# A change to a kernel

A Trainium2 kernel in raw Bass. Each change is traced through the code before it is run; then its result is given, and at the end why.

## The inputs

From the reference program:

~~~python
kernel_name = 'mk_gnn_preln_d4_gnn_r8_636a00'
~~~

The reference program's inputs, by name, type and shape:

~~~text
x: float32 [6250, 128]
src: int32 [106250]
dst: int32 [106250]
edge_attr3_4x1: float32 [106250, 4, 1]
edge_type_64: int32 [106250]
edge_weight1: float32 [106250, 1]
L0_gnn_W_self0: float32 [128, 128]
L0_gnn_W_neigh0: float32 [128, 128]
L0_gnn_b0: float32 [128]
L0_gnn_W_self1: float32 [128, 128]
L0_gnn_W_neigh1: float32 [128, 128]
L0_gnn_b1: float32 [128]
L0_gnn_W_self2: float32 [128, 128]
L0_gnn_W_neigh2: float32 [128, 128]
L0_gnn_b2: float32 [128]
L1_gnn_coeffs_t: float32 [3]
L1_gnn_lin_weight: float32 [3, 128, 128]
L1_gnn_lin_bias: float32 [3, 128]
L1_gnn_att_src: float32 [3, 1, 4, 32]
L1_gnn_att_dst: float32 [3, 1, 4, 32]
L3_gnn_weight: float32 [16, 128, 128]
L3_gnn_w_comp: float32 [64, 16]
L3_gnn_h_bias: float32 [128]
L3_gnn_loop_weight: float32 [128, 128]
~~~

## The kernel

This version passes the check below. Parts that the changes do not touch are left out, as marked.

~~~python
from contextlib import ExitStack
import concourse.bass as bass
from concourse import mybir
F32 = mybir.dt.float32
BF16 = mybir.dt.bfloat16
I32 = mybir.dt.int32
ALU = mybir.AluOpType
ACT = mybir.ActivationFunctionType
AX = mybir.AxisListType.X
P = 128
NODES = 6250
FEAT = 128
HEADS = 4
HC = FEAT // HEADS
EDGES = 106250
RELS = 64
BASES = 16
COEFS = 3
BLOCKS = -(-NODES // P)
LAST = NODES - (BLOCKS - 1) * P
ROWS = BLOCKS * P
EP = 125
EC = EDGES // EP
CT = 10
CHUNKS = EC // CT
CU = 5
CI = CHUNKS // CU
CB = CT * BLOCKS
SU = 10
SI = EC // SU
UNROLL = 16
HALF = UNROLL // 2
MAX_TILES = (EDGES + BLOCKS * (P - 1)) // P
TILES = -(-MAX_TILES // UNROLL) * UNROLL
ITERS = TILES // UNROLL
RING = 4
W = 8
AUX = FEAT + HEADS
GB = 7
# ... lines 40 to 44 left out
assert EP * EC == EDGES and CI * CU * CT == EC and SI * SU == EC and GB * GI == BLOCKS
assert TILES % 8 == 0 and TILES // 8 <= P and CB <= 512
PASSES = ["sage0 F", "sage1 F", "sage2 F", "peak F", "share F", "gat F",
          "rk0 F", "rk0 R", "rk1 F", "rk1 R", "rk2 F", "rk2 R", "rk3 F", "rk3 R", "rel F"]
GATHERED = [p for p in PASSES if p != "share F"]
# ... lines 50 to 55 stand in the diff
    with ExitStack() as ctx:
        def sb(name, shape, dt=F32):
            return ctx.enter_context(nc.sbuf_tensor(name, shape, dt))
        def sem(name):
# ... lines 60 to 66 left out
        list_dram = {"F": dram("list_f", (P * TILES, W)), "R": dram("list_r", (P * TILES, W))}
        block_dram = {"F": dram("block_f", (TILES,), I32), "R": dram("block_r", (TILES,), I32)}
        X = sb("X", [P, BLOCKS, FEAT])
        H = sb("H", [P, BLOCKS, FEAT])
        work = sb("work", [P, BLOCKS * (FEAT + AUX)])
        K = work[:, 0:BLOCKS * FEAT].rearrange("p (b f) -> p b f", f=FEAT)
        ACC = work[:, BLOCKS * FEAT:].rearrange("p (b f) -> p b f", f=AUX)
        lists = {"F": sb("list_F", [P, TILES, W]), "R": sb("list_R", [P, TILES, W])}
        other = {"F": sb("other_F", [P, TILES]), "R": sb("other_R", [P, TILES])}
        block_of = {"F": sb("block_F", [1, TILES], I32), "R": sb("block_R", [1, TILES], I32)}
        rows = sb("rows", [P, UNROLL, AUX])
# ... lines 78 to 87 stand in the diff
        ones = sb("ones", [P, P], BF16)
        zeros = sb("zeros", [P, 512], BF16)
        w_pair = sb("w_pair", [P, 6, FEAT])
        bias = sb("bias", [P, 5, FEAT])
        a_src = sb("a_src", [P, FEAT])
        a_dst = sb("a_dst", [P, FEAT])
# ... lines 94 to 99 left out
        PEAK = sb("PEAK", [P, BLOCKS, HEADS])
        ADM = sb("ADM", [P, BLOCKS, 2 * HEADS])
        REC = sb("REC", [P, BLOCKS, HEADS])
        peak_tile = sb("peak_tile", [P, HEADS])
        turned_a = sb("turned_a", [P, GB, P])
        turned_b = sb("turned_b", [P, GB, P])
# ... lines 106 to 117 stand in the diff
        bases_sb = work[0:BASES, RELS * FEAT:RELS * FEAT + 4096].rearrange("b (i o) -> b i o", o=32)
        def place(at, n, dt=F32, p=EP):
            v = work[0:p, at:at + n]
            return v if dt == F32 else v.bitcast(dt)
        src_i, dst_i, type_i = (place(EC * k, EC, I32) for k in range(3))
        norm_f = place(EC * 3, EC)
        attr_f = place(EC * 4, EC * HEADS)
        hi_f = {"F": place(EC * 8, EC), "R": place(EC * 9, EC)}
# ... lines 126 to 145 stand in the diff
        x_loaded = sem("x_loaded")
        iotas = sem("iotas")
        consts = sem("consts")
# ... lines 149 to 154 left out
        blocks_ready = sem("blocks_ready")
        blocks_written = sem("blocks_written")
        blocks_loaded = sem("blocks_loaded")
        records_ready = sem("records_ready")
        staged = sem("staged")
        scattered = [sem(f"scattered{s}") for s in range(SU)]
        list_loaded = sem("list_loaded")
        step = sem("step")
# ... lines 163 to 168 left out
        tile_members = sem("tile_members")
        tile_scaled = sem("tile_scaled")
        summed = sem("summed")
        added = sem("added")
        diag_ready = sem("diag_ready")
        turned = sem("turned")
        turned_copied = sem("turned_copied")
# ... lines 176 to 195 left out
        go = sem("go")
# ... lines 197 to 209 left out
        def _(sp):
            for view, arr in ((src_i, src), (dst_i, dst), (type_i, edge_type)):
                sp.dma_start(view, arr.rearrange("(p c) -> p c", p=EP)).then_inc(raw_loaded, 16)
            sp.dma_start(norm_f, edge_weight.rearrange("(p c) o -> p (c o)", p=EP)).then_inc(raw_loaded, 16)
            sp.dma_start(attr_f, edge_attr.rearrange("(p c) h o -> p (c h o)", p=EP)).then_inc(raw_loaded, 16)
            sp.wait_ge(pads_ready, 2)
            for key in "FR":
                sp.dma_start(list_dram[key].rearrange("(p t) w -> p (t w)", p=P),
                             lists[key][:, :, :].rearrange("p t w -> p (t w)")).then_inc(pads_written, 16)
            sp.dma_start(X[:, 0:BLOCKS - 1, :], x[0:(BLOCKS - 1) * P, :].rearrange("(b p) f -> p b f", p=P)).then_inc(x_loaded, 16)
            sp.dma_start(X[0:LAST, BLOCKS - 1, :], x[(BLOCKS - 1) * P:NODES, :]).then_inc(x_loaded, 16)
            for k, key in enumerate("FR"):
                sp.wait_ge(blocks_ready, k + 1)
# ... lines 223 to 231 stand in the diff
            for name in TABLES:
                sp.wait_ge(table_ready, n + 1)
                rows_of = ACC[:, :, 0:FEAT] if name in ("rk1", "rk2", "rk3") else H[:, :, :]
                sp.dma_start(table.rearrange("(b p) f -> p b f", p=P), rows_of).then_inc(table_written, 16)
                n += 1
                if name == "gat":
# ... lines 238 to 243 stand in the diff
                else:
                    sp.wait_ge(rel_copied, 4 * q)
                sp.dma_start(bases_sb, rel_weight[:, :, q * 32:(q + 1) * 32]).then_inc(bases_loaded, 16)
            rel_rows = rel_table.rearrange("(b p r) f -> p b (r f)", p=P, r=RELS)
            for q in range(4):
                if q < 3:
                    sp.wait_ge(rel_staged, q + 1)
                    sp.dma_start(rel_rows[:, 0, q * SQ:(q + 1) * SQ], stage[:, q, :]).then_inc(rel_written[q], 16)
            sp.wait_ge(rel_staged, 4)
            sp.dma_start(rel_rows[:, 0, 3 * SQ:], stage[:, 0, :]).then_inc(rel_written[0], 16)
            with sp.Fori(0, (BLOCKS - 1) // 3) as i:
                for n in range(12):
                    sp.wait_ge(rel_staged, i * 12 + (5 + n))
                    sp.dma_start(rel_rows[:, bass.ds(i * 3 + (1 + n // 4), 1), (n % 4) * SQ:(n % 4 + 1) * SQ],
                                 stage[:, (n + 1) % 3, :]).then_inc(rel_written[(n + 1) % 3], 16)
            sp.wait_ge(result_ready, 1)
            sp.dma_start(out[0:(BLOCKS - 1) * P, :].rearrange("(b p) f -> p b f", p=P), X[:, 0:BLOCKS - 1, :]).then_inc(written, 16)
            sp.dma_start(out[(BLOCKS - 1) * P:NODES, :], X[0:LAST, BLOCKS - 1, :]).then_inc(written, 16)
            sp.wait_ge(written, 32)
        @block.gpsimd
        def _(pool):
# ... lines 265 to 279 stand in the diff
                with pool.Fori(0, ITERS) as i:
                    for s in range(UNROLL):
                        if s % HALF == 0:
                            pool.wait_ge(index_ready, i * 2 + (n0 // HALF + s // HALF + 1))
                            pool.sem_inc(go, 1)
                        pool.wait_ge(summed, i * UNROLL + (m0 + s + 1))
# ... lines 286 to 291 stand in the diff
                    table_at(pool, stage_name)
                    gathers(name, table, FEAT)
                elif stage_name == "peak":
                    pool.wait_ge(table_written, 16 * 5)
                    gathers(name, peak_table, HEADS)
                else:
# ... lines 298 to 303 stand in the diff
            loads += [(w_loop[:, :], loop_weight), (w_comp_t[:, :], w_comp.rearrange("r b -> b r")),
                      (coef[:, :], coeffs.partition_broadcast(P)), (bias[:, 4, :], h_bias.partition_broadcast(P))]
            loads += [(bias[:, n, :], b.partition_broadcast(P)) for n, b in enumerate((b0, b1, b2))]
            loads += [(turned_a[:, 0:COEFS, :], lin_weight.rearrange("b o i -> o b i")),
                      (turned_a[:, 3:3 + COEFS, :], lin_bias.rearrange("b o -> (b o)").partition_broadcast(P)),
                      (turned_b[:, 0:COEFS, :], att_src.rearrange("b q h c -> (b q h c)").partition_broadcast(P)),
                      (turned_b[:, 3:3 + COEFS, :], att_dst.rearrange("b q h c -> (b q h c)").partition_broadcast(P))]
# ... lines 311 to 333 stand in the diff
                key = name[-1]
                with act.Fori(0, ITERS) as i:
                    for h in range(2):
                        act.wait_ge(summed, i * UNROLL + (n0 + (h + 1) * HALF))
                        act.sem_inc(go, 1)
                        nc.scalar.copy(index[:, h * HALF:(h + 1) * HALF],
                                       lists[key][:, bass.ds(i * UNROLL + h * HALF, HALF), word]).then_inc(index_ready, 1)
# ... lines 341 to 343 left out
            def peak_pass():
                n0, g0 = tiles_before(PASSES, "peak F"), tiles_before(GATHERED, "peak F")
                def refill(i_from, h):
                    act.wait_ge(summed, i_from * UNROLL + (n0 + UNROLL + (h + 1) * HALF))
                    act.sem_inc(go, 1)
                    nc.scalar.copy(index[:, h * HALF:(h + 1) * HALF],
                                   lists["F"][:, bass.ds(i_from * UNROLL + UNROLL + h * HALF, HALF), 0]).then_inc(index_ready, 1)
# ... lines 351 to 360 stand in the diff
                                   lists["F"][:, h * HALF:(h + 1) * HALF, 0]).then_inc(index_ready, 1)
                with act.Fori(0, ITERS - 1) as i:
                    for s in range(UNROLL):
# ... lines 364 to 366 left out
                    refill(i, 1)
                for s in range(UNROLL):
                    diagonals(ITERS - 1, s)
# ... lines 370 to 384 stand in the diff
                    act.wait_ge(peak_consts, 1)
                    peak_pass()
                elif name == "share F":
                    share_pass()
                else:
                    if name == "rk0 F":
# ... lines 391 to 396 stand in the diff
                self.dve, self.n, self.reg, self.per = dve, 0, None, 0
            def __call__(self, ins, wait=True):
                self.n += 1
                ins.then_inc(step, 1)
                if wait:
                    self.dve.wait_ge(step, self.n if self.reg is None else self.reg * self.per + self.n)
            def enter(self, reg, per):
                self.reg, self.per, self.n0 = reg, per, self.n
# ... lines 405 to 409 left out
        def _(dve):
            v = nc.vector
            def move(into, of):
                return v.tensor_scalar(into, of, 1.0, None, ALU.mult)
            st = Steps(dve)
            dve.sem_inc(chunk_ranked, 2)
            dve.sem_inc(added, RING)
# ... lines 417 to 422 stand in the diff
            v.tensor_scalar(earlier[:, :], iota[:, :], part[:, 0:1], None, ALU.is_gt).then_inc(consts, 1)
            v.memset(ones[:, :], 1.0).then_inc(consts, 1)
            v.memset(zeros[:, :], 0.0).then_inc(consts, 1)
            st(v.memset(rows[:, :, :], 1.0), False)
            st(v.memset(X[:, BLOCKS - 1, :], 0.0), False)
            for key in "FR":
                st(v.memset(lists[key][:, :, :], 0.0))
                v.memset(lists[key][:, :, 2], -1.0).then_inc(pads_ready, 1)
# ... lines 431 to 444 left out
            def members(key, i, t, m0):
                dve.wait_ge(chunk_summed, i * CU + (m0 + t + 1))
                hi = hi_f[key][:, bass.ds(i * CU * CT + t * CT, CT)].unsqueeze(2).to_broadcast([EP, CT, BLOCKS])
                v.tensor_tensor(member_bf[:, t, :].rearrange("p (c b) -> p c b", b=BLOCKS), hi,
                                iota[0:EP, 0:BLOCKS].unsqueeze(1).to_broadcast([EP, CT, BLOCKS]),
                                ALU.is_equal).then_inc(chunk_members, 1)
            for k, key in enumerate("FR"):
# ... lines 452 to 476 left out
                with dve.Fori(0, CI) as i:
# ... lines 478 to 480 left out
                    for t in range(CU):
                        dve.wait_ge(chunk_summed, i * CU + (m0 + t + 1 + CU))
# ... lines 483 to 486 left out
                        dve.sem_inc(go, 1)
                        st(v.tensor_reduce(pos_f[:, bass.ds(i * CU * CT + t * CT, CT)], rank3, AX, ALU.add), False)
                        v.tensor_tensor(carry, carry, ps[:, 3 + t % 3, 0:BLOCKS], ALU.add).then_inc(chunk_ranked, 1)
                        dve.wait_ge(chunk_ranked, i * CU + (k * CHUNKS + t + 1 + 2))
# ... lines 491 to 494 left out
                v.scalar_tensor_tensor(out=to_row[key], in0=key_t, scalar=float(TILES), in1=to_row[key],
                                       op0=ALU.mult, op1=ALU.add).then_inc(records_ready, 1)
                dve.wait_ge(records_ready, k + 1)
            dve.wait_ge(weights_loaded, 16 * 17)
            for into, of in ((bias[:, 3, :], turned_a[:, 3:6, :]), (a_src[:, :], turned_b[:, 0:3, :]),
                             (a_dst[:, :], turned_b[:, 3:6, :]), (mean[:, 0, :], turned_a[:, 0:3, :])):
                st(v.tensor_scalar(into, of[:, 0, :], coef[:, 0:1], None, ALU.mult))
                for n in range(1, COEFS):
                    ins = v.scalar_tensor_tensor(out=into, in0=of[:, n, :], scalar=coef[:, n:n + 1], in1=into, op0=ALU.mult, op1=ALU.add)
                    if n == COEFS - 1:
                        ins.then_inc(gat_mixed, 1)
                    else:
                        st(ins)
# ... lines 508 to 527 stand in the diff
                st(v.tensor_tensor(K, H[:, :, :], H[:, :, :], ALU.mult))
                st(v.tensor_reduce(stat[:, 1, :], K, AX, ALU.add))
                v.tensor_scalar(stat[:, 1, :], stat[:, 1, :], 1.0 / FEAT, LN_EPS, ALU.mult, ALU.add).then_inc(variance, 1)
                dve.wait_ge(root, k + 1)
                st(v.reciprocal(stat[:, 3, :], stat[:, 2, :]))
                st(v.tensor_tensor(H[:, :, :], H[:, :, :], wide(stat[:, 3, :]), ALU.mult))
            def relu_to_table():
                v.tensor_scalar(H[:, :, :], H[:, :, :], 0.0, None, ALU.max).then_inc(table_ready, 1)
            def block_sums(name, width=FEAT, weights=None, aux=None, scale_by_weight=False):
                key = name[-1]
                n0, g0, a0 = tiles_before(PASSES, name), tiles_before(GATHERED, name), tiles_before(ACCUMULATED, name)
                with dve.Fori(0, ITERS) as i:
                    st.enter(i, (1 if weights == "attr" else 0) + (UNROLL if aux else 0))
                    blk = blocks_of_body(mybir.EngineType.DVE, key, i)
# ... lines 542 to 544 left out
                    for s in range(UNROLL + 2):
                        if s < UNROLL:
                            dve.wait_ge(summed, i * UNROLL + (n0 + s + UNROLL - RING + 1))
                            node = lists[key][:, bass.ds(i * UNROLL + s, 1), 2]
                            if scale_by_weight:
                                v.tensor_scalar(onehot[:, s % RING, :], iota[:, :], node, lists[key][:, bass.ds(i * UNROLL + s, 1), 7],
                                                ALU.is_equal, ALU.mult).then_inc(tile_members, 1)
                            else:
                                v.tensor_scalar(onehot[:, s % RING, :], iota[:, :], node, None, ALU.is_equal).then_inc(tile_members, 1)
                            if weights:
# ... lines 555 to 559 left out
                                v.tensor_tensor(scaled[:, s % RING, 0:FEAT].rearrange("p (h c) -> p h c", c=HC),
                                                rows[:, s, 0:FEAT].rearrange("p (h c) -> p h c", c=HC),
                                                w.unsqueeze(2).to_broadcast([P, HEADS, HC]), ALU.mult).then_inc(tile_scaled, 1)
                        if s >= 2:
                            q = s - 2
                            dve.wait_ge(summed, i * UNROLL + (n0 + q + UNROLL + 1))
                            dve.wait_ge(added, i * UNROLL + (a0 + q + RING))
                            at = ACC[:, bass.ds(blk[q], 1), 0:width].rearrange("p b f -> p (b f)")
                            v.tensor_tensor(at, at, ps[:, q % RING, 0:width], ALU.add).then_inc(added, 1)
                    st.leave(ITERS)
                dve.wait_ge(added, a0 + TILES + RING)
            def dense(k):
                pair = k < 3
                with dve.Fori(0, GI) as i:
# ... lines 574 to 576 left out
                    if pair:
                        st(hold, False)
                        v.tensor_tensor(mean[:, :, :], ACC[:, bass.ds(i * GB, GB), 0:FEAT],
                                        rdeg[:, bass.ds(i * GB, GB)].unsqueeze(2).to_broadcast([P, GB, FEAT]), ALU.mult).then_inc(dense_in, 1)
# ... lines 581 to 583 left out
                    ins = v.tensor_copy(turned_a[:, :, :].rearrange("p g f -> p (g f)"), ps[:, 0:2, :].rearrange("p k f -> p (k f)")[:, 0:GB * P])
                    if pair:
                        st(ins, False)
                        ins = v.tensor_copy(turned_b[:, :, :].rearrange("p g f -> p (g f)"), ps[:, 2:4, :].rearrange("p k f -> p (k f)")[:, 0:GB * P])
                    ins.then_inc(dense_copied, 1)
                    dve.wait_ge(dense_out, i + c)
                    hv = H[:, bass.ds(i * GB, GB), :]
                    st(v.tensor_tensor(hv, ps[:, 4:6, :].rearrange("p k f -> p (k f)")[:, 0:GB * P].rearrange("p (g f) -> p g f", f=FEAT),
                                       bias[:, k, :].unsqueeze(1).to_broadcast([P, GB, FEAT]), ALU.add))
                    if k < 2:
# ... lines 594 to 601 stand in the diff
                if k == 0:
                    st(v.tensor_scalar(rdeg[:, :], ACC[:, :, FEAT], 1.0, None, ALU.max))
                    st(v.reciprocal(rdeg[:, :], rdeg[:, :]))
                dve.wait_ge(table_written, 16 * (k + 1))
# ... lines 606 to 612 left out
            for vec, into in ((a_src, PEAK[:, :, :]), (a_dst, ADM[:, :, 0:HEADS])):
                st(v.tensor_tensor(K, H[:, :, :], vec[:, :].unsqueeze(1).to_broadcast([P, BLOCKS, FEAT]), ALU.mult))
                st(v.tensor_reduce(into, K.rearrange("p b (h c) -> p b h c", c=HC), AX, ALU.add))
            v.memset(peak_tile[:, 0:1], 0.0).then_inc(table_ready, 1)
            v.memset(peak_tile[:, 1:2], 0.0).then_inc(table_ready, 1)
            dve.wait_ge(table_ready, 5)
            st(v.memset(ADM[:, :, HEADS:], -BIG))
# ... lines 620 to 637 stand in the diff
                        at = ADM[:, bass.ds(blk[q], 1), HEADS:].rearrange("p b h -> p (b h)")
                        v.tensor_tensor(at, at, peak_tile[:, :], ALU.max).then_inc(added, 1)
                st.leave(ITERS)
            dve.wait_ge(added, a0 + TILES + RING)
            dve.wait_ge(table_written, 16 * 5)
            st(v.tensor_tensor(PEAK[:, :, :], ADM[:, :, HEADS:], ADM[:, :, 0:HEADS], ALU.add))
            st(v.scalar_tensor_tensor(out=ADM[:, :, HEADS:], in0=PEAK[:, :, :], scalar=SLOPE, in1=PEAK[:, :, :], op0=ALU.mult, op1=ALU.max))
# ... lines 645 to 654 stand in the diff
                dve.wait_ge(shares_exp, i + 1)
                st(v.tensor_tensor(alpha16[:, 0, :, :], share[:, bass.ds(i * UNROLL, UNROLL), :], adm16[:, :, 0:HEADS], ALU.add))
                st(v.scalar_tensor_tensor(out=alpha16[:, 1, :, :], in0=alpha16[:, 0, :, :], scalar=SLOPE, in1=alpha16[:, 0, :, :], op0=ALU.mult, op1=ALU.max))
                v.tensor_tensor(alpha16[:, 1, :, :], alpha16[:, 1, :, :], adm16[:, :, HEADS:], ALU.subtract).then_inc(shares_raw, 1)
# ... lines 659 to 670 left out
            st(v.tensor_tensor(X[:, :, :], X[:, :, :], H[:, :, :], ALU.add))
            for k in range(4):
                if k:
# ... lines 674 to 679 stand in the diff
                    st(v.tensor_scalar(REC[:, :, :], ACC[:, :, FEAT:AUX], TINY, None, ALU.max))
                    st(v.reciprocal(REC[:, :, :], REC[:, :, :]))
                for h in range(HEADS):
                    part_of = ACC[:, :, h * HC:(h + 1) * HC]
                    st(v.tensor_tensor(part_of, part_of, REC[:, :, h].unsqueeze(2).to_broadcast([P, BLOCKS, HC]), ALU.mult), h == HEADS - 1)
                st(v.scalar_tensor_tensor(out=X[:, :, :], in0=A, scalar=(0.125, 0.375, 0.375, 0.125)[k], in1=X[:, :, :], op0=ALU.mult, op1=ALU.add))
                if k == 0:
                    st(v.tensor_copy(K, A))
                    v.scalar_tensor_tensor(out=A, in0=A, scalar=1.0 / 3.0, in1=H[:, :, :], op0=ALU.mult, op1=ALU.add).then_inc(table_ready, 1)
                elif k == 1:
                    st(v.scalar_tensor_tensor(out=A, in0=K, scalar=-1.0 / 3.0, in1=A, op0=ALU.mult, op1=ALU.add))
                    st(v.scalar_tensor_tensor(out=K, in0=K, scalar=2.0 / 3.0, in1=A, op0=ALU.mult, op1=ALU.subtract))
                    v.tensor_tensor(A, A, H[:, :, :], ALU.add).then_inc(table_ready, 1)
                elif k == 2:
                    st(v.tensor_tensor(A, A, K, ALU.add))
                    v.tensor_tensor(A, A, H[:, :, :], ALU.add).then_inc(table_ready, 1)
            norm_relu(3)
            v.tensor_scalar(H[:, :, :], H[:, :, :], 0.0, None, ALU.max).then_inc(bases_free, 1)
            dve.wait_ge(bases_free, 1)
            with dve.Fori(0, GI) as i:
                st.enter(i, 0)
                move(held[:, :, :], H[:, bass.ds(i * GB, GB), :]).then_inc(dense_in, 1)
                dve.wait_ge(dense_turned, i + (7 * 4 + 1))
                move(H[:, bass.ds(i * GB, GB), :], ps[:, 0:2, :].rearrange("p k f -> p (k f)")[:, 0:GB * P].rearrange("p (g f) -> p g f", f=P)).then_inc(dense_copied, 1)
                st.leave(GI)
            for g in range(FEAT // 8):
                dve.wait_ge(rel_mixed, g + 1)
                v.tensor_copy(W_REL.rearrange("p (r o) -> p o r", o=FEAT)[:, g * 8:(g + 1) * 8, :],
                              ps[:, 6 + g % 2, :].rearrange("p (o r) -> p o r", r=RELS)).then_inc(rel_copied, 1)
            v.tensor_copy(held[:, 0, :], H[:, 0, :]).then_inc(block_held, 1)
            for u in range(4):
# ... lines 711 to 713 left out
                v.tensor_copy(stage[:, u % 3, :], ps[:, 4 * (u % 2):4 * (u % 2) + 4, :].rearrange("p k f -> p (k f)")).then_inc(rel_staged, 1)
            with dve.Fori(0, (BLOCKS - 1) // 3) as i:
                move(held[:, 0:3, :], H[:, bass.ds(i * 3 + 1, 3), :]).then_inc(block_held, 1)
                for n in range(12):
                    dve.wait_ge(rel_product, i * 12 + (5 + n))
                    dve.wait_ge(rel_written[(n + 1) % 3], i * 64 + 16 * ((4 + n) // 3))
                    v.tensor_copy(stage[:, (n + 1) % 3, :], ps[:, 4 * (n % 2):4 * (n % 2) + 4, :].rearrange("p k f -> p (k f)")).then_inc(rel_staged, 1)
            st(v.memset(ACC, 0.0))
            block_sums("rel F", scale_by_weight=True)
            with dve.Fori(0, GI) as i:
                st.enter(i, 3)
                move(held[:, :, :], H[:, bass.ds(i * GB, GB), :]).then_inc(dense_in, 1)
# ... lines 726 to 731 left out
                st.leave(GI)
            v.memset(peak_tile[:, :], 0.0).then_inc(result_ready, 1)
        @block.tensor
        def _(pe):
# ... lines 736 to 741 stand in the diff
                with pe.Fori(0, CI) as i:
                    for t in range(CU):
                        pe.wait_ge(chunk_members, i * CU + (2 * k * CHUNKS + t + 1))
                        mm(ps[:, 6, 0:CB], ones[0:EP, :], member_bf[:, t, :], start=False, stop=False, skip_group_check=True).then_inc(chunk_summed, 1)
                mm(ps[:, 6, 0:CB], ones[0:EP, :], zeros[0:EP, 0:CB], start=False, stop=True).then_inc(counts_closed, 1)
                with pe.Fori(0, CI) as i:
                    for t in range(CU):
                        pe.wait_ge(chunk_members, i * CU + ((2 * k + 1) * CHUNKS + t + 1))
                        pe.wait_ge(chunk_ranked, i * CU + (k * CHUNKS + t + 1))
# ... lines 751 to 758 left out
                        for c in range(CT):
                            ins = mm(total, ones[0:EP, :], member_bf[:, t, c * BLOCKS:(c + 1) * BLOCKS], start=(c == 0), stop=(c == CT - 1))
                        ins.then_inc(chunk_summed, 1)
            pe.wait_ge(gat_mixed, 4)
            tr(ps[:, 7, 0:FEAT], mean[:, 0, :], ident[:, :]).then_inc(gat_turned, 1)
            def block_sums(name, width=FEAT, weighted=False):
                n0, g0, a0 = tiles_before(PASSES, name), tiles_before(GATHERED, name), tiles_before(ACCUMULATED, name)
                with pe.Fori(0, ITERS) as i:
                    for s in range(UNROLL):
                        pe.wait_ge(tile_members, i * UNROLL + (n0 + s + 1))
# ... lines 769 to 775 left out
                        mm(ps[:, s % RING, 0:width], onehot[:, s % RING, :], right, start=True, stop=True).then_inc(summed, 1)
            def turn(dst_bank, of, j):
                return tr(ps[:, dst_bank + j // 4, (j % 4) * P:(j % 4 + 1) * P], of, ident[:, :])
            def dense(k):
                pair = k < 3
                with pe.Fori(0, GI) as i:
                    pe.wait_ge(dense_in, i + (7 * k + 1))
                    for j in range(GB):
                        ins = turn(0, held[:, j, :], j)
                        if pair:
                            ins = turn(2, mean[:, j, :], j)
                    ins.then_inc(dense_turned, 1)
                    pe.wait_ge(dense_copied, i + (7 * k + 1))
                    for j in range(GB):
                        o = ps[:, 4 + j // 4, (j % 4) * P:(j % 4 + 1) * P]
                        ins = mm(o, turned_a[:, j, :], w_pair[:, 2 * k, :] if pair else w_gat[:, :], start=True, stop=not pair)
                        if pair:
                            ins = mm(o, turned_b[:, j, :], w_pair[:, 2 * k + 1, :], start=False, stop=True)
                    ins.then_inc(dense_out, 1)
# ... lines 795 to 799 left out
            n0, a0 = tiles_before(PASSES, "peak F"), tiles_before(ACCUMULATED, "peak F")
            with pe.Fori(0, ITERS) as i:
                for s in range(UNROLL):
                    o = ps[:, s % RING, :]
                    pe.wait_ge(tile_members, i * UNROLL + (n0 + s + 1))
# ... lines 805 to 825 stand in the diff
                    block_sums(f"rk{k} {key}", AUX if k == 0 else FEAT, True)
            with pe.Fori(0, GI) as i:
                pe.wait_ge(dense_in, i + (7 * 4 + 1))
                pe.wait_ge(dense_copied, i + 7 * 4)
                for j in range(GB):
                    ins = turn(0, held[:, j, :], j)
                ins.then_inc(dense_turned, 1)
            for g in range(FEAT // 8):
# ... lines 834 to 836 left out
                for o in range(8):
                    ins = mm(ps[:, 6 + g % 2, o * RELS:(o + 1) * RELS], bases_sb[:, :, (g % 4) * 8 + o], w_comp_t[:, :], start=True, stop=True)
                ins.then_inc(rel_mixed, 1)
            pe.wait_ge(dense_copied, 7 * 5)
            pe.wait_ge(rel_copied, FEAT // 8)
            def product(n):
                q = n % 4
                for c in range(4):
                    ins = mm(ps[:, 4 * (n % 2) + c, :], held[:, n // 4, :],
                             W_REL[:, (4 * q + c) * 512:(4 * q + c + 1) * 512], start=True, stop=True)
                ins.then_inc(rel_product, 1)
# ... lines 848 to 858 left out
            with pe.Fori(0, GI) as i:
                pe.wait_ge(dense_in, i + (7 * 5 + 1))
                for j in range(GB):
                    ins = mm(ps[:, 4 + j // 4, (j % 4) * P:(j % 4 + 1) * P], held[:, j, :],
# ... lines 863 to 883 left out
~~~

## The check

Each version is built for the chip and then run in the instruction-level simulator with its race detector on. The run must end, and the outputs must be finite and agree with the reference within bounds. A version can fail by a data race, a semaphore race, a deadlock, NaN or inf, wrong values, a read of memory that it has not written, or a refusal by the build. The simulator fills memory that was never written with NaN and refuses most reads of bytes that still belong to an earlier tile. The race detector takes semaphore waits and drains, with what follows from them, as order. Queue order serves between TensorE's matmuls and transposes, except in the row-tile case below; on another engine it does not order a compute instruction's write after an earlier compute instruction's read, whatever the distance. It also counts as data races, when nothing orders them, two engines on one PSUM bank and 32-partition quadrant, reads included; two matmuls from different row tiles of one tiling mode into one bank and quadrant; and two Pool instructions in which different Q7 cores both read or both write the same 16 partitions, the cores being counted from each operand's start partition. A wait on an engine's compute instruction covers its earlier compute instructions. Most reads of SBUF or PSUM bytes last written under another tensor's name are refused, padding included.

## Change 1, to the kernel above

~~~diff
--- before.py
+++ after.py
@@ -50,6 +50,7 @@
 ACCUMULATED = [p for p in PASSES if p not in ("share F",)]
 WEIGHTED = [p for p in PASSES if p[:3] in ("gat", "rk0", "rk1", "rk2", "rk3")]
 TABLES = ["sage0", "sage1", "sage2", "gat", "rk0", "rk1", "rk2", "rk3"]
+PAUSES = {"sage0 F": 12, "sage1 F": 12, "sage2 F": 24, "peak F": 29, "gat F": 8}
 def gnn_kernel(nc, x, src, dst, edge_attr, edge_type, edge_weight, W_self0, W_neigh0, b0, W_self1,
                W_neigh1, b1, W_self2, W_neigh2, b2, coeffs, lin_weight, lin_bias, att_src, att_dst,
                rel_weight, w_comp, h_bias, loop_weight, out):
@@ -78,10 +79,13 @@
         scaled = sb("scaled", [P, RING, AUX])
         onehot = sb("onehot", [P, RING, P])
         index = sb("index", [P, UNROLL], I32)
+        record = sb("record", [EP, SU, W])
+        target = sb("target", [EP, SU], I32)
         share16 = sb("share16", [P, UNROLL, HEADS])
         iota_i = sb("iota_i", [P, P], I32)
         part_i = sb("part_i", [P, 1], I32)
         iota = sb("iota", [P, P])
+        iota_bf = sb("iota_bf", [P, P], BF16)
         part = sb("part", [P, 1])
         ident = sb("ident", [P, P])
         earlier = sb("earlier", [P, P], BF16)
@@ -106,12 +110,15 @@
         mean = sb("mean", [P, GB, P])
         held = rows[:, :, :].rearrange("p s f -> p (s f)")[:, 0:GB * P].rearrange("p (g f) -> p g f", f=P)
         share = work[:, 0:TILES * HEADS].rearrange("p (t h) -> p t h", h=HEADS)
-        diag = work[:, BLOCKS * FEAT:BLOCKS * FEAT + 2 * HEADS * P].rearrange("p (s h e) -> p s h e", s=2, h=HEADS)
-        absent = work[:, BLOCKS * FEAT + 2 * HEADS * P:BLOCKS * FEAT + 2 * HEADS * P + RING * P // 2].bitcast(BF16).rearrange("p (s e) -> p s e", s=RING)
-        never = work[:, BLOCKS * FEAT + 2048:BLOCKS * FEAT + 2048 + P // 2].bitcast(BF16)
-        member = work[:, BLOCKS * FEAT + 2560:BLOCKS * FEAT + 2560 + RING * P].rearrange("p (s e) -> p s e", s=RING)
-        adm16 = work[:, BLOCKS * FEAT + 3200:BLOCKS * FEAT + 3200 + UNROLL * 2 * HEADS].rearrange("p (t h) -> p t h", h=2 * HEADS)
-        alpha16 = work[:, BLOCKS * FEAT + 3400:BLOCKS * FEAT + 3400 + 2 * UNROLL * HEADS].rearrange("p (s t h) -> p s t h", s=2, h=HEADS)
+        scratch = work[:, BLOCKS * FEAT:]
+        diag = scratch[:, 0:RING * HEADS * P].rearrange("p (s h e) -> p s h e", s=RING, h=HEADS)
+        absent = scratch[:, 2048:2048 + RING * P // 2].bitcast(BF16).rearrange("p (s e) -> p s e", s=RING)
+        never = scratch[:, 2304:2304 + P // 2].bitcast(BF16)
+        adm16 = scratch[:, 3200:3200 + UNROLL * 2 * HEADS].rearrange("p (t h) -> p t h", h=2 * HEADS)
+        alpha16 = scratch[:, 3400:3400 + 2 * UNROLL * HEADS].rearrange("p (s t h) -> p s t h", s=2, h=HEADS)
+        hflat = H[:, :, :].rearrange("p b f -> p (b f)")
+        onehot4 = hflat[:, 0:2 * RING * P].rearrange("p (s t e) -> p s t e", s=2, t=RING)
+        member4 = hflat[:, 2 * RING * P:4 * RING * P].rearrange("p (s t e) -> p s t e", s=2, t=RING)
         W_REL = work[:, 0:RELS * FEAT]
         SQ = 4 * 512
         stage = lists["R"][:, :, :].rearrange("p t w -> p (t w)")[:, 0:3 * SQ].rearrange("p (s n) -> p s n", s=3)
@@ -126,20 +133,17 @@
         key_t = place(EC * 10, EC, I32)
         pos_f = place(EC * 11, EC)
         self_f = place(EC * 12, EC)
-        hflat = H[:, :, :].rearrange("p b f -> p (b f)")
-        to_row = {"F": hflat[0:EP, 0:EC].bitcast(I32), "R": hflat[0:EP, EC:2 * EC].bitcast(I32)}
-        member_bf = hflat[0:EP, 2 * EC:2 * EC + CU * CB // 2].bitcast(BF16).rearrange("p (s n) -> p s n", s=CU)
-        rank_t = hflat[0:EP, 3600:3600 + CB]
-        carry = hflat[:, 4100:4100 + BLOCKS]
-        small = hflat[:, 4150:4150 + 8 * BLOCKS].rearrange("p (k b) -> p k b", k=8)
-        small_i = hflat[:, 4550:4550 + BLOCKS].bitcast(I32)
-        tile_no_i = hflat[:, 4600:4608].bitcast(I32)
-        tile_no = hflat[:, 4608:4616]
-        tile_blk = hflat[:, 4616:4624]
-        tile_blk_i = hflat[:, 4624:4632].bitcast(I32)
-        tile_cmp = hflat[:, 4640:4640 + 8 * BLOCKS].rearrange("p (t b) -> p t b", b=BLOCKS)
-        record = hflat[0:EP, 5100:5100 + SU * W].rearrange("p (t w) -> p t w", w=W)
-        row16 = hflat[0:EP, 5200:5200 + SU].bitcast(I32)
+        to_row = {"F": place(0, EC, I32), "R": other["R"][0:EP, 0:EC].bitcast(I32)}
+        member_bf = work[0:EP, 900:900 + CU * CB // 2].bitcast(BF16).rearrange("p (s n) -> p s n", s=CU)
+        rank_t = work[0:EP, 2200:2200 + CB]
+        carry = work[:, 2700:2700 + BLOCKS]
+        small = work[:, 2750:2750 + 5 * BLOCKS].rearrange("p (k b) -> p k b", k=5)
+        small_i = work[:, 3150:3150 + BLOCKS].bitcast(I32)
+        tile_no_i = work[:, 11060:11068].bitcast(I32)
+        tile_no = work[:, 11068:11076]
+        tile_blk = work[:, 11076:11084]
+        tile_blk_i = work[:, 11084:11092].bitcast(I32)
+        tile_cmp = work[:, 11100:11100 + 8 * BLOCKS].rearrange("p (t b) -> p t b", b=BLOCKS)
         ps = ctx.enter_context(nc.psum_tensor("ps", [P, 8, 512], F32))
         raw_loaded = sem("raw_loaded")
         weights_loaded = sem("weights_loaded")
@@ -223,9 +227,9 @@
                 sp.dma_start(block_dram[key].rearrange("(p j) -> p j", j=8), tile_blk_i[0:TILES // 8, :]).then_inc(blocks_written, 16)
                 sp.wait_ge(blocks_written, 16 * (k + 1))
                 sp.dma_start(block_of[key][:, :], block_dram[key].rearrange("(o t) -> o t", o=1)).then_inc(blocks_loaded, 16)
-            for k, key in enumerate("FR"):
-                for s in range(SU):
-                    sp.wait_ge(scattered[s], 16 * SI * (k + 1))
+            def load_list(k, key):
+                for q in range(SU):
+                    sp.wait_ge(scattered[q], 16 * SI * (k + 1))
                 sp.dma_start(lists[key][:, :, :].rearrange("p t w -> p (t w)"),
                              list_dram[key].rearrange("(p t) w -> p (t w)", p=P)).then_inc(list_loaded, 16)
             n = 0
@@ -238,6 +242,10 @@
                     sp.wait_ge(table_ready, n + 1)
                     sp.dma_start(peak_table.rearrange("(b p) h -> p b h", p=P), PEAK[:, :, :]).then_inc(table_written, 16)
                     n += 1
+                if name == "sage0":
+                    load_list(0, "F")
+                if name == "rk0":
+                    load_list(1, "R")
             for q in range(4):
                 if q == 0:
                     sp.wait_ge(bases_free, 1)
@@ -265,15 +273,28 @@
             nc.gpsimd.iota(iota_i[:, :], pattern=[[1, P]], base=0, channel_multiplier=0).then_inc(iotas, 1)
             nc.gpsimd.iota(part_i[:, :], pattern=[[0, 1]], base=0, channel_multiplier=1).then_inc(iotas, 1)
             nc.gpsimd.iota(tile_no_i, pattern=[[1, 8]], base=0, channel_multiplier=8).then_inc(iotas, 1)
+            def scatters(k, key, i, first=False):
+                half = SU // 2
+                for h in range(2):
+                    a = h * half
+                    if not first:
+                        for q in range(a, a + half):
+                            pool.wait_ge(scattered[q], i * 16 + 16 * SI * k)
+                            pool.sem_inc(go, 1)
+                    c = slice(a, a + half) if first else bass.ds(i * SU + a, half)
+                    nc.gpsimd.tensor_copy(target[:, a:a + half], to_row[key][:, c]).then_inc(staged, 1)
+                    nc.gpsimd.tensor_copy(record[:, a:a + half, :], lists[key][0:EP, c, :]).then_inc(staged, 1)
+                    pool.wait_ge(staged, 2 * h + 2 if first else i * 4 + (4 * SI * k + 2 * h + 2))
+                    if not first:
+                        pool.sem_inc(go, 1)
+                    for q in range(a, a + half):
+                        pool.indirect_dma_start(out=list_dram[key], out_offset=bass.IndirectOffsetOnAxis(ap=target[:, q:q + 1], axis=0),
+                                                in_=record[:, q, :], in_offset=None).then_inc(scattered[q], 16)
             pool.wait_ge(pads_written, 32)
-            for k, key in enumerate("FR"):
-                with pool.Fori(0, SI) as i:
-                    for s in range(SU):
-                        if s % (SU // 2) == 0:
-                            pool.wait_ge(staged, i * 4 + (4 * SI * k + 2 + 2 * (s // (SU // 2))))
-                            pool.sem_inc(go, 1)
-                        pool.indirect_dma_start(out=list_dram[key], out_offset=bass.IndirectOffsetOnAxis(ap=row16[:, s:s + 1], axis=0),
-                                                in_=record[:, s, :], in_offset=None).then_inc(scattered[s], 16)
+            pool.wait_ge(records_ready, 1)
+            scatters(0, "F", 0, first=True)
+            with pool.Fori(1, SI) as i:
+                scatters(0, "F", i)
             def gathers(name, from_table, columns):
                 n0 = tiles_before(GATHERED, name)
                 m0 = tiles_before(PASSES, name)
@@ -286,6 +307,7 @@
                         pool.sem_inc(go, 1)
                         pool.indirect_dma_start(out=rows[:, s, 0:columns], out_offset=None, in_=from_table,
                                                 in_offset=bass.IndirectOffsetOnAxis(ap=index[:, s:s + 1], axis=0)).then_inc(landed[s], 16)
+            done = 0
             for name in GATHERED:
                 stage_name = name.split()[0]
                 if stage_name in TABLES:
@@ -298,6 +320,12 @@
                     for s in range(3):
                         pool.wait_ge(rel_written[s], 16 * len([n for n in range(4 * BLOCKS) if n % 3 == s]))
                     gathers(name, rel_table, FEAT)
+                if name in PAUSES:
+                    pool.wait_ge(records_ready, 2)
+                    with pool.Fori(done, done + PAUSES[name]) as i:
+                        scatters(1, "R", i)
+                    done += PAUSES[name]
+            assert done == SI
         @block.scalar
         def _(act):
             loads = [(w_pair[:, n, :], w) for n, w in enumerate((W_self0, W_neigh0, W_self1, W_neigh1, W_self2, W_neigh2))]
@@ -311,23 +339,6 @@
             for view, arr in loads:
                 act.dma_start(view, arr).then_inc(weights_loaded, 16)
             act.sem_inc(shares_exp, 1)
-            for k, key in enumerate("FR"):
-                act.wait_ge(records_ready, k + 1)
-                for s in range(SU):
-                    if k:
-                        act.wait_ge(scattered[s], 16 * SI)
-                for h in range(2):
-                    a, b = h * SU // 2, (h + 1) * SU // 2
-                    nc.scalar.copy(row16[:, a:b], to_row[key][:, a:b]).then_inc(staged, 1)
-                    nc.scalar.copy(record[:, a:b, :], lists[key][0:EP, a:b, :]).then_inc(staged, 1)
-                with act.Fori(1, SI) as i:
-                    for h in range(2):
-                        a, n = h * SU // 2, SU // 2
-                        for s in range(a, a + n):
-                            act.wait_ge(scattered[s], i * 16 + 16 * SI * k)
-                            act.sem_inc(go, 1)
-                        nc.scalar.copy(row16[:, a:a + n], to_row[key][:, bass.ds(i * SU + a, n)]).then_inc(staged, 1)
-                        nc.scalar.copy(record[:, a:a + n, :], lists[key][0:EP, bass.ds(i * SU + a, n), :]).then_inc(staged, 1)
             def indices(name):
                 n0 = tiles_before(PASSES, name)
                 word = 1 if name == "rel F" else 0
@@ -351,10 +362,10 @@
                 def diagonals(i, s):
                     act.wait_ge(landed[s], i * 16 + (g0 + 16))
                     act.sem_inc(go, 1)
-                    act.wait_ge(summed, i * UNROLL + (n0 + s + UNROLL - 1))
+                    act.wait_ge(summed, i * UNROLL + (n0 + s + UNROLL - RING + 1))
                     act.sem_inc(go, 1)
-                    for h in range(HEADS):
-                        nc.scalar.mul(diag[:, s % 2, h, :], ident[:, :], rows[:, s, h:h + 1]).then_inc(diag_ready, 1)
+                    for h in range(HEADS - 1):
+                        nc.scalar.mul(diag[:, s % RING, h, :], ident[:, :], rows[:, s, h:h + 1]).then_inc(diag_ready, 1)
                 for h in range(2):
                     act.wait_ge(summed, n0 + (h + 1) * HALF)
                     nc.scalar.copy(index[:, h * HALF:(h + 1) * HALF],
@@ -370,15 +381,15 @@
             def share_pass():
                 n0 = tiles_before(PASSES, "share F")
                 with act.Fori(0, ITERS) as i:
-                    for s in range(UNROLL):
-                        act.wait_ge(turned, i * UNROLL + (s + 1))
-                        nc.scalar.copy(member[:, s % RING, :], ps[:, 4 + s % 2, 0:P]).then_inc(turned_copied, 1)
+                    for g in range(UNROLL // RING):
+                        act.wait_ge(turned, i * (UNROLL // RING) + (g + 3))
+                        nc.scalar.copy(member4[:, g % 2, :, :].rearrange("p t e -> p (t e)"), ps[:, 4 + g % 2, :]).then_inc(turned_copied, 1)
                     act.wait_ge(shares_raw, i + 1)
                     act.sem_inc(go, 1)
                     at = share[:, bass.ds(i * UNROLL, UNROLL), :]
                     nc.scalar.activation(at, alpha16[:, 1, :, :], ACT.Exp).then_inc(shares_exp, 1)
-            act.wait_ge(list_loaded, 32)
             root_of(0)
+            act.wait_ge(list_loaded, 16)
             for name in PASSES:
                 if name == "peak F":
                     root_of(1)
@@ -391,6 +402,8 @@
                         root_of(2)
                     if name == "rel F":
                         root_of(3)
+                    if name == "rk0 R":
+                        act.wait_ge(list_loaded, 32)
                     indices(name)
         class Steps:
             def __init__(self, dve):
@@ -417,6 +430,7 @@
             dve.sem_inc(fetch_read, 1)
             dve.wait_ge(iotas, 3)
             st(v.tensor_copy(iota[:, :], iota_i[:, :]), False)
+            st(v.tensor_copy(iota_bf[:, :], iota_i[:, :]), False)
             st(v.tensor_copy(part[:, :], part_i[:, :]), False)
             st(v.tensor_copy(tile_no, tile_no_i))
             v.tensor_scalar(ident[:, :], iota[:, :], part[:, 0:1], None, ALU.is_equal).then_inc(consts, 1)
@@ -508,20 +522,19 @@
             dve.wait_ge(gat_mixed, 4)
             dve.wait_ge(gat_turned, 1)
             st(v.tensor_copy(w_gat[:, :], ps[:, 7, 0:FEAT]))
-            dve.wait_ge(list_loaded, 32)
-            for key in "FR":
+            def list_back(k, key):
+                dve.wait_ge(list_loaded, 16 * (k + 1))
                 node = lists[key][:, :, 2]
                 st(v.tensor_scalar(other[key][:, :], node, float(P), None, ALU.is_lt))
                 st(v.scalar_tensor_tensor(out=node, in0=other[key][:, :], scalar=float(P), in1=node, op0=ALU.mult, op1=ALU.add))
                 st(v.tensor_scalar(node, node, float(-P), None, ALU.add))
-            dve.wait_ge(blocks_loaded, 32)
             def wide(a):
                 return a.unsqueeze(2).to_broadcast([P, BLOCKS, FEAT])
             def heads(a):
                 return a.rearrange("p b (h c) -> p (b h) c", c=HC)
             def over_heads(a):
                 return a.rearrange("p b h -> p (b h)").unsqueeze(2).to_broadcast([P, BLOCKS * HEADS, HC])
-            def norm_relu(k):
+            def norm_relu(k, K=K):
                 st(v.tensor_reduce(stat[:, 0, :], X[:, :, :], AX, ALU.add))
                 st(v.tensor_scalar(stat[:, 0, :], stat[:, 0, :], -1.0 / FEAT, None, ALU.mult))
                 st(v.tensor_tensor(H[:, :, :], X[:, :, :], wide(stat[:, 0, :]), ALU.add))
@@ -594,8 +607,10 @@
                         st(v.tensor_scalar(hv, hv, 0.0, None, ALU.max))
                     st.leave(GI)
             dve.wait_ge(x_loaded, 32)
-            norm_relu(0)
+            norm_relu(0, ACC[:, :, 0:FEAT])
             relu_to_table()
+            list_back(0, "F")
+            dve.wait_ge(blocks_loaded, 32)
             for k in range(3):
                 st(v.memset(ACC, 0.0))
                 block_sums(f"sage{k} F", width=AUX if k == 0 else FEAT)
@@ -620,18 +635,19 @@
             v.tensor_scalar(never, ident[:, :], -BIG, None, ALU.mult).then_inc(peak_consts, 1)
             n0, g0, a0 = tiles_before(PASSES, "peak F"), tiles_before(GATHERED, "peak F"), tiles_before(ACCUMULATED, "peak F")
             with dve.Fori(0, ITERS) as i:
-                st.enter(i, 3 * UNROLL)
+                st.enter(i, 4 * UNROLL)
                 blk = blocks_of_body(mybir.EngineType.DVE, "F", i)
-                for s in range(UNROLL + 2):
+                for s in range(UNROLL + 3):
                     if s < UNROLL:
                         dve.wait_ge(summed, i * UNROLL + (n0 + s + UNROLL - RING + 1))
                         node = lists["F"][:, bass.ds(i * UNROLL + s, 1), 2]
                         dve.wait_ge(landed[s], i * 16 + (g0 // UNROLL * 16 + 16))
                         st(move(share[:, bass.ds(i * UNROLL + s, 1), :].rearrange("p t h -> p (t h)"), rows[:, s, 0:HEADS]), False)
                         st(v.tensor_scalar(onehot[:, s % RING, :], iota[:, :], node, None, ALU.is_equal), False)
-                        v.tensor_scalar(absent[:, s % RING, :], iota[:, :], node, None, ALU.not_equal).then_inc(tile_members, 1)
-                    if s >= 2:
-                        q = s - 2
+                        st(v.tensor_scalar(diag[:, s % RING, HEADS - 1, :], ident[:, :], rows[:, s, HEADS - 1:HEADS], None, ALU.mult), False)
+                        v.tensor_scalar(absent[:, s % RING, :], iota_bf[:, :], node, None, ALU.not_equal).then_inc(tile_members, 1)
+                    if s >= 3:
+                        q = s - 3
                         dve.wait_ge(summed, i * UNROLL + (n0 + q + UNROLL + 1))
                         dve.wait_ge(added, i * UNROLL + (a0 + q + RING))
                         st(v.tensor_reduce(peak_tile[:, :], ps[:, q % RING, :].rearrange("p (h e) -> p h e", h=HEADS), AX, ALU.max))
@@ -645,10 +661,11 @@
             n0 = tiles_before(PASSES, "share F")
             with dve.Fori(0, ITERS) as i:
                 st.enter(i, 2)
-                for s in range(UNROLL):
-                    dve.wait_ge(summed, i * UNROLL + (n0 + s + UNROLL - RING + 1))
-                    v.tensor_scalar(onehot[:, s % RING, :], iota[:, :], lists["F"][:, bass.ds(i * UNROLL + s, 1), 2], None,
-                                    ALU.is_equal).then_inc(tile_members, 1)
+                for g in range(UNROLL // RING):
+                    dve.wait_ge(turned, i * (UNROLL // RING) + (g + 1))
+                    v.tensor_tensor(onehot4[:, g % 2, :, :], iota[:, :].unsqueeze(1).to_broadcast([P, RING, P]),
+                                    lists["F"][:, bass.ds(i * UNROLL + g * RING, RING), 2].unsqueeze(2).to_broadcast([P, RING, P]),
+                                    ALU.is_equal).then_inc(tile_members, RING)
                 dve.wait_ge(summed, i * UNROLL + (n0 + 2 * UNROLL))
                 v.tensor_copy(adm16.rearrange("p t h -> p (t h)"), ps[:, 6, 0:UNROLL * 2 * HEADS]).then_inc(fetch_read, 1)
                 dve.wait_ge(fetch_read, i + 2)
@@ -674,6 +691,8 @@
                     dve.wait_ge(table_written, 16 * (6 + k))
                 st(v.memset(ACC, 0.0))
                 for key in "FR":
+                    if k == 0 and key == "R":
+                        list_back(1, "R")
                     block_sums(f"rk{k} {key}", width=AUX if k == 0 else FEAT, weights="attr", aux="attr" if k == 0 else None)
                 A = ACC[:, :, 0:FEAT]
                 if k == 0:
@@ -736,6 +755,7 @@
             mm, tr = nc.tensor.matmul, nc.tensor.transpose
             pe.sem_inc(chunk_summed, CU)
             pe.sem_inc(summed, UNROLL)
+            pe.sem_inc(turned, 2)
             pe.wait_ge(consts, 4)
             for k in range(2):
                 mm(ps[:, 6, 0:CB], ones[0:EP, :], zeros[0:EP, 0:CB], start=True, stop=False)
@@ -805,21 +825,25 @@
                     pe.wait_ge(added, i * UNROLL + (a0 + s + 1))
                     mm(o.rearrange("p (h e) -> p h e", h=HEADS), absent[:, s % RING, :],
                        never.unsqueeze(1).to_broadcast([P, HEADS, P]), start=True, stop=False)
-                    pe.wait_ge(diag_ready, i * UNROLL * HEADS + HEADS * (s + 1))
-                    mm(o, onehot[:, s % RING, :], diag[:, s % 2, :, :].rearrange("p h e -> p (h e)"), start=False, stop=True).then_inc(summed, 1)
+                    pe.wait_ge(diag_ready, i * UNROLL * (HEADS - 1) + (HEADS - 1) * (s + 1))
+                    mm(o, onehot[:, s % RING, :], diag[:, s % RING, :, :].rearrange("p h e -> p (h e)"), start=False, stop=True).then_inc(summed, 1)
             n0 = tiles_before(PASSES, "share F")
             with pe.Fori(0, ITERS) as i:
                 blk = blocks_of_body(mybir.EngineType.PE, "F", i)
                 pe.wait_ge(fetch_read, i + 1)
-                for s in range(UNROLL + 1):
-                    if s < UNROLL:
-                        pe.wait_ge(tile_members, i * UNROLL + (n0 + s + 1))
-                        tr(ps[:, 4 + s % 2, 0:P], onehot[:, s % RING, :], ident[:, :]).then_inc(turned, 1)
-                    if s >= 1:
-                        q = s - 1
-                        pe.wait_ge(turned_copied, i * UNROLL + (q + 1))
-                        mm(ps[:, 6, q * 2 * HEADS:(q + 1) * 2 * HEADS], member[:, q % RING, :],
-                           ADM[:, bass.ds(blk[q], 1), :].rearrange("p b h -> p (b h)"), start=True, stop=True).then_inc(summed, 1)
+                for g in range(UNROLL // RING + 1):
+                    if g < UNROLL // RING:
+                        pe.wait_ge(tile_members, i * UNROLL + (n0 + (g + 1) * RING))
+                        for t in range(RING):
+                            ins = tr(ps[:, 4 + g % 2, t * P:(t + 1) * P], onehot4[:, g % 2, t, :], ident[:, :])
+                        ins.then_inc(turned, 1)
+                    if g >= 1:
+                        pe.wait_ge(turned_copied, i * (UNROLL // RING) + g)
+                        for t in range(RING):
+                            q = (g - 1) * RING + t
+                            ins = mm(ps[:, 6, q * 2 * HEADS:(q + 1) * 2 * HEADS], member4[:, (g - 1) % 2, t, :],
+                                     ADM[:, bass.ds(blk[q], 1), :].rearrange("p b h -> p (b h)"), start=True, stop=True)
+                        ins.then_inc(summed, RING)
             block_sums("gat F", AUX, True)
             for k in range(4):
                 for key in "FR":
~~~

### Trace

**Step 1. Hunks in order.**
- `PAUSES` gives five passes a share of the R scatters.
- `record`, `target` and `iota_bf` become tensors of their own.
- `diag` grows to four slots. `absent` and `never` move inside `scratch`; `adm16` and `alpha16` keep their offsets there. `onehot4` and `member4` lie in H.
- `to_row`, `member_bf`, `rank_t`, `carry`, `small`, `tile_*` move from H into `work` and `other["R"]`.
- SP: `load_list` for F follows the sage0 table, for R the rk0 table.
- Pool: `scatters` does staging and scattering. The ACT staging loops go.
- ACT: three diagonals per tile, grouped share copies, split `list_loaded` waits.
- DVE: `list_back`, `norm_relu(0, ACC...)`, moved `blocks_loaded` wait, fourth diagonal, lag 3, grouped one-hots.
- PE: `turned` preset to 2, new `diag_ready` counts, grouped transposes.

**Step 2. Constants.** BLOCKS 49, EC 850, SI 85, TILES 880, ITERS 55, CB 490. The pauses are 12+12+24+29+8 = 85, so `assert done == SI` holds. New bytes per partition are 320 + 40 + 256, a small growth.

**Step 3. Scatter counts.** F trip 0 brings `staged` to 2 and then 4, and the waits ask 2 and 4. Trip 1 asks 4+2 and 4+4. R trip 0 asks 340+2 after F's 85*4 = 340. `scattered[q]` is waited at 16i for F and 1360+16i for R before its slot is rewritten. The last R trip, 84, asks 1360+1344 = 2704, the sum of the earlier scatters. Only one DMA per semaphore is in flight. Both Pool copies start at partition 0, so each Q7 core keeps its own partitions. Row numbers below 112640 are exact in fp32.

**Step 4. Do the R scatters meet a changed source?** `to_row["R"]` is in `other["R"]`, written again only by `list_back(1, "R")` after `list_loaded` 32. SP issues that load after all `scattered[q]` reach 2720. `lists["R"]` is not written in between. Pool needs `records_ready` 2, which DVE gives before the passes. Pool finishes the gat pause before the rk0 gathers, so SP's wait after rk0 is met and no cycle forms.

**Step 5. Is F's row list safe?** `to_row["F"]` is `work` 0..849. `norm_relu(0, ACC[:, :, 0:FEAT])` avoids it. The default K is written only after `list_back(0, "F")` has waited for the list, hence for all F scatters.

**Step 6. Moved setup scratch.** `member_bf` is 900..2124, `rank_t` 2200..2689, `carry` 2700..2748, `small` 2750..2994, `small_i` 3150..3198. These lie over dst, type and norm inputs, and `to_row["F"]` over src. The last reads of those inputs, and whether `small` is indexed past 4, are in left out lines.

**Step 7. Peak.** `diag` takes scratch 0..2047, `absent` 2048..2303, `never` 2304..2367. DVE's plain steps per tile are share copy, one-hot, fourth diagonal and reduce, so `4 * UNROLL` fits. ACT gives 3 increments per tile; PE asks 48i+3(s+1). Tile 4 rewrites slot 0 after `summed` shows tile 0 done. PE's tile 4 needs `added` a0+5, one real add, which DVE gives at s = 3. The last tiles drain at s = 16, 17, 18. No cycle. Values 0..127 are exact in `iota_bf`.

**Step 8. Share.** With the preset 2, DVE's g = 2 asks `turned` 3: group 0 turned, slot 0 free. ACT's g = 0 asks 3: group 0 turned. PE writes bank 4 again at g = 2 after `turned_copied` 1 at g = 1. ACT's rewrite of `member4` slot 0 at g = 2 waits for transposes issued after group 0's products. On trip i+1 all four copies have been waited for. H's table reader is covered by `table_written` 80, and the reads of H after gat follow left out lines. `tile_members` and `summed` rise by 4 per group, 16 per trip. The Trainium skill's overview gives compute increments as 1, so steps of 4 are a small build risk.

**Step 9. What does the moved `blocks_loaded` wait leave open?** `tile_blk_i` is now `work[:, 11084:11092]`, and ACC begins at 6272. Offset 4812 is block 36 (36*132 = 4752), columns 60..67. Those columns are below 128, so `norm_relu(0, ACC[:, :, 0:FEAT])` writes exactly these bytes at `tensor_tensor(K, H, H)`.

The other party is SP's DMA from `tile_blk_i[0:TILES // 8, :]` into `block_dram["R"]`, released by `blocks_ready` 2. Its completion is `blocks_written` 32. Before the change, DVE passed `dve.wait_ge(blocks_loaded, 32)` ahead of `norm_relu(0)`, and the load behind it follows that write. Now that wait stands after `relu_to_table()`.

**Step 10. Does another wait close it?** After the key loop DVE waits for `weights_loaded` (ACT's DMAs), `gat_mixed`, `gat_turned` (PE) and `x_loaded`. SP issues the x loads before the block writes, so their completion says nothing of those. `records_ready` is DVE's own. `root` comes after the K write. `list_loaded` is now later as well. No printed line carries `blocks_written` 32 to DVE. A wait may stand in left out lines 452 to 476, since reuse of `tile_blk_i` at k = 1 needs at least count 16; count 16 does not cover the R DMA. The long ranking loops separate the two in time, but the detector does not take elapsed time as order.

**Step 11. Remaining places.** ACT reads list F after count 16 and list R after 32. DVE changes only word 2 of the lists while ACT reads word 0 or 1. `norm_relu`'s default K keeps the old view later.

**Step 12. Forecast.** Scatter, peak and share protocols close. The unordered write over `tile_blk_i` is met first, at the first layer norm, unless an unseen wait covers count 32. Hidden uses of the overlaid inputs and increments of 4 rank below it. The forecast is a data race between SP's block DMA and DVE's write to ACC.

Verdict before the run: it fails with a data race (chance of passing: 45 in 100).

### Result

The version failed with a data race.

~~~text
RaceCondition: Single-core race (core 0)
WRITE(work) without proper synchronization with prior op READ(work) that updates blocks_written to 32, but this WRITE only waited on blocks_written >= 16. The prior op is SDMA packets on HWDGE queue of SP (qSPDynamicHW) engines 0,1,2,3,4,5,6,7,8,9,10 (#11 on engine 0).
Prior Instruction I-67 :  SP DMACopy wait:S[blocks_ready]>=2 out=[dt.int32@block_r_set:[[8, 110], [1, 8]]] in=[dt.int32@work_set+11084:[[12740, 110], [1, 8]]] queue=qSPDynamicHW mode=Copy oob_is_err=True cce_op=AluOpType.bypass single_packet=False ant_dge_precooked=True  update:S[blocks_written]+=16
Current Instruction I-4184 : DVE TensorTensor wait:S[step]>=593 out=[dt.float32@work_set+6272:[[12740, 128], [132, 49], [1, 128]]] in=[dt.float32@H_set:[[6272, 128], [1, 6272]], dt.float32@H_set:[[6272, 128], [1, 6272]]] op=AluOpType.mult  update:S[step]++1
~~~

## Trying a fix

Step 9 found this. I-67 is SP's R DMA reading `tile_blk_i` at 11084, raising `blocks_written` to 32. I-4184 is the K multiply over `work` from 6272, ordered only after 16. Its `blocks_loaded` wait must again precede `norm_relu(0, ACC[:, :, 0:FEAT])`.

~~~diff
--- before.py
+++ after.py
@@ -608,8 +608,8 @@
                     st.leave(GI)
             dve.wait_ge(x_loaded, 32)
+            dve.wait_ge(blocks_loaded, 32)
             norm_relu(0, ACC[:, :, 0:FEAT])
             relu_to_table()
             list_back(0, "F")
-            dve.wait_ge(blocks_loaded, 32)
             for k in range(3):
                 st(v.memset(ACC, 0.0))
~~~

SP issues the R load of `block_of` only after `blocks_written` 32, so `blocks_loaded` 32 orders the K write after the DMA's read. The wait also stays ahead of the first block sums. SP issues both block loads before it waits for any table, so no cycle forms. No count or space changes. The remaining risk is a later fault in the regrouped peak or share pass, or an overlay used in left-out lines, hidden by this early stop. Chance of passing: 82 in 100.

The patched version passed the check.

The run confirms that `blocks_loaded` 32 orders the DMA's read before the K write; the patched version was not run on a chip. The patch cures the fault and restores the earlier order. "must again precede" is too strong: `blocks_written` 32 ahead of that write would serve too, without waiting for the R load to land. Given up is the overlap of the first layer norm with that load; the rest of the change stays.

## Why change 1 failed

The rule is the Trainium skill's, on its page "DMA: Bandwidth & Descriptors": only the full increment means that all of a DMA's data has moved. Before the change `tile_blk_i` lay in H, and the `blocks_loaded` wait stood ahead of `norm_relu(0)`; SP issues each block load only after `sp.wait_ge(blocks_written, 16 * (k + 1))`. On a chip the missing order is real, and a late DMA would store squares as block numbers; the long work between makes that unlikely.

The trace in hindsight. Steps 9 and 10 decided it, and they hold: the bytes, the moved wait, and the finding that no printed line carries count 32 to DVE. Step 10 rested in part on left-out lines, expecting a wait for at least 16 there; the message gives exactly 16 and shows no hidden wait for 32. Step 6 left the reuse of the raw inputs and the indexing of `small` open, and step 8 left H's later readers and the increments of 4 open. The patched version keeps those lines and passes, so in the simulator they hold.

To carry over. When a buffer that a DMA reads moves into other storage, or a completion wait is moved later, intersect the buffer's offsets with each write that the wait does not precede, and look on the writing engine for a wait on the DMA's full count or on something ordered after it.
